# Two-layer attention, projection and neighbour-correlation convolution over eight images

A Trainium2 kernel in Tile, and a series of changes to it. Each change is traced through the code, then its result is given.

The kernel takes eight images of 768 channels by 32 x 32 pixels; iteration `b` interleaves the attention of image `b` with the correlations and convolution of image `b - 1`. A `Clock` object models engine times in Python and so decides the order in which instructions are emitted, while the framework adds slots and semaphores from the dependencies between tiles. `work_off` alternates attention steps, units of `rest` and the eight `gram` calls of the list `beside`. Each `gram` multiplies a block of 128 pixels by the image rows from that block on into a PSUM tile of tag `sm`; `out` copies it to a `win` tile and stores it to the DRAM tile `windowed`, with strides that let `diagonals` read the neighbours of all pixels back along diagonals. The softmax denominators of the last head pair are summed on TensorE, inverted on VectorE and multiplied into `self.ot` by `sum_up_last`.

## The inputs

The reference program's inputs, by name, type and shape:

~~~text
x: float32 [8, 768, 32, 32]
L0_conv_W_qkv: float32 [2304, 768]
L0_conv_W_proj: float32 [768, 768]
L0_conv_b_proj: float32 [768]
L1_conv_conv_w: float32 [768, 796]
L1_conv_conv_b: float32 [768]
~~~

## The kernel

This version passes the check below. Parts that the changes do not touch are left out, as marked.

~~~python
import concourse.bass as bass
import concourse.tile as tile
from concourse import bass_isa, mybir
from concourse._compat import with_exitstack
from concourse.masks import make_identity
F32 = mybir.dt.float32
AF = mybir.ActivationFunctionType
ALU = mybir.AluOpType
AX = mybir.AxisListType
PSUM = bass.MemoryType.PSUM
DRAM = bass.MemoryType.DRAM
P = 128
NB, C, H, W = 8, 768, 32, 32
N = H * W
J = C // P
NH, HD = 12, 64
HP = NH // 2
MT = N // P
HF = N // 2
GN_EPS = 1e-5
NORM_EPS2 = 1e-24
STEP = (33, 32, 31, 1)
RUNS = ((0, 0, 4), (31, -1, 3), (62, -2, 5), (93, -3, 7))
HW = W // 2
TALL, WIDE = MT // 2 + 3, HW + 3
AHEAD_OF = [o for first, _, count in RUNS for o in range(first, first + count)][1:]
NA = len(AHEAD_OF)
PAD = 99
SPAN = TALL * WIDE
WIN = SPAN + 3
PITCH = WIN + 3
ROW = PAD + N + PAD
NCORR = 28
PICKED = ((1, 1), (31, 1), (62, 2), (93, 3))
CHANNELS = [first + apart * n for first, apart in PICKED for n in range(3)]
NS = len(CHANNELS)
NCH = 2 * NS + 4
NROW = NA + 2
HH = NH // 2
JH = J // 2
KW = HH * HD
STEPS = 4
AHEAD, LAG = 3, 4
SUMMED = ((0, 3, 4, 5), (3, 4, 5))
KVBLOCKS = 5
TBLOCKS = 7
HELD = 12
TAIL = 0.0
EXP, SUM, STEP_US = 1.07, 1.15, 1.73
KV_US, T_US, CORR_US = 1.93, 2.58, 1.2
GRAM_US = 1.4
WARM, BRIDGE = 42, (3, 7)
BANK = {1: "x", 6: "x", 7: "x", 4: "x", 5: "y", 3: "y", 2: "z"}
FIRST, LAST = (1, 5, 2), (4, 3, 2)
PAIR = ((0, 1), (1, 1), (0, 5), (1, 5), (0, 6), (1, 6), (0, 3), (0, 7), (1, 7), (1, 3), (0, 4), (1, 4), (0, 2), (1, 2))
SINGLE = ((2, 1), (2, 5), (2, 6), (2, 3), (2, 7), (2, 2), (2, 4))
ORDER = (1, 5, 6, 3, 7, 4, 2)
QUADS = PAIR[:10] + ((0, 2),) + PAIR[10:12] + ((1, 2), (2, 5), (2, 1)) + SINGLE[2:]
FOUR = P // 4
LOWS = (
# ... lines 61 to 63 left out
OPENING = PAIR[:2] + PAIR[-2:] + PAIR[2:-2]
def conv_order(b):
    return QUADS if b < NB - 2 else (PAIR[:-2] if b == NB - 2 else PAIR) + SINGLE
def windows(ap, *dims):
    return bass.AP(tensor=ap.tensor, offset=ap.offset, ap=[list(d) for d in dims])
class Clock:
    def __init__(self):
        self.now, self.count, self.jobs = 0.0, 0, []
        self.act, self.rows, self.poll = 0.0, ([], []), lambda: None
        self.dve = 0.0
    def after(self, us, job):
        self.count += 1
        self.jobs.append((self.now + us, self.count, job))
    def after_dve(self, us, job):
        self.after(max(self.dve - self.now, 0.0) + us, job)
    def act_work(self, us, may, job, row=0):
        self.rows[row].append((us, may, job))
    def feed_act(self):
        while self.act <= self.now + 1.0:
            self.poll()
            firsts = [(row, row[0][1]()) for row in self.rows if row]
            can = [(max(at - self.act, 0.0) > 0.3, n) for n, (_, at) in enumerate(firsts) if at is not None]
            if not can:
                return
            row, at = firsts[min(can)[1]]
            us, _, job = row.pop(0)
            self.act = max(self.act, at, self.now - 2.0) + us
            job()
    def pass_time(self, us):
        until = self.now + us
        while True:
            self.feed_act()
            due = min(self.jobs, key=lambda j: j[:2], default=None)
            if due is None or due[0] > until:
                break
            self.jobs.remove(due)
            self.now = max(self.now, due[0])
            due[2]()
        self.now = until
        self.feed_act()
    def wait(self, *keys, ready):
        while not ready.issuperset(keys):
            self.pass_time(0.5)
    def settle(self):
        while self.jobs:
            self.pass_time(1.0)
class Vector:
    FIXED = {"tensor_tensor_reduce": 0.25, "bn_aggr": 0.4}
    PER_ELEMENT = {"reciprocal": 0.0062, "tensor_scalar": 0.0007, "memset": 0.0005}
    def __init__(self, engine, clock):
        self.engine, self.clock = engine, clock
# ... lines 115 to 128 left out
def two_layers(ctx, tc, x, wkv, wproj, bproj, wconv, wcorr, bconv, out):
    nc = tc.nc
    def pool(name, bufs, **kw):
        return ctx.enter_context(tc.tile_pool(name=name, bufs=bufs, **kw))
# ... lines 133 to 159 left out
    def work(shape, name):
        return wk.tile(shape, F32, tag="wk", name=name)
    def other(shape, name):
        return smp.tile(shape, F32, tag="sm", name=name)
    def small(name):
        return other([P, 512], name)
    xv = x.rearrange("b (p j) n -> b p j n", j=J)
    ov = out.rearrange("b (p j) n -> b p j n", j=J)
    def image_tile(pl, tag, name):
        return pl.tile([P, J, N], F32, tag=tag, name=name)
    def load(t, src, *queues):
        for j in range(J):
            (queues or (nc.sync,))[j % max(len(queues), 1)].dma_start(out=t[:, j, :], in_=src[:, j, :])
        return t
    def act_copy(us, to, at):
        nc.scalar.copy(to, at)
        clock.act = max(clock.act, clock.now) + us
    def kv_block(half, row, col):
        at = col * C + half * KW
        return wkv[:, row * JH : (row + 1) * JH, at : at + KW]
    def t_block(kind, row, col):
        w = wproj if kind == "p" else wconv
        return w[:, col * JH : (col + 1) * JH, row * JH : (row + 1) * JH, :]
    kv_sums = {(h, p): dconst.tile([P, JH, KW], F32, name=f"kvs{h}_{p}") for h in range(2) for p in (4, 5, 6, 7)}
    t_sums = {(k, p): dconst.tile([P, JH, JH, P], F32, name=f"ts{k}_{p}") for k in "pc" for p in (3, 5, 6, 7)}
    class WeightSums:
        def __init__(self, which, *queues):
            self.which = which
            flat = image_tile(fpool, "f", f"ws{which}").rearrange("p j n -> p (j n)")
            self.at = [flat[:, n * JH * KW : (n + 1) * JH * KW] for n in range(5)]
            for n in range(4):
                r, c = divmod(n, 2)
                queue = queues[n % len(queues)]
                if which in (0, 1):
                    queue.dma_start(out=self.at[n].rearrange("p (k m) -> p k m", k=JH), in_=kv_block(which, r, c))
                else:
                    to = self.at[n].rearrange("p (k m) -> p k m", k=JH)
                    queue.dma_start(out=to, in_=t_block(which, r, c).rearrange("p k i m -> p k (i m)"))
# ... lines 198 to 221 left out
    class KvStream:
        def __init__(self):
            self.keys = [
                (b, h, d, p)
                for b in range(NB) for h in range(2) for d in range(2) for p in ORDER if p in (1, 2) or b + h + d
            ]
            self.loaded, self.tiles, self.gone = 0, {}, set()
        def fill(self, most=None):
            while self.loaded < (most or len(self.keys)):
# ... lines 231 to 233 left out
                t = kvpool.tile([P, JH, KW], F32, tag="kv", name=f"kv{b}_{h}_{d}_{p}")
# ... lines 235 to 246 left out
    class TStream:
        def __init__(self):
            self.keys = []
            for b in range(NB + 1):
                for kind in ["c"] * (b > 0) + ["p"] * (b < NB):
                    self.keys += [(kind, g, p) for g, p in (conv_order(b - 1) if kind == "c" else LOWS)]
            at = len(self.keys) - len(PAIR + SINGLE)
            self.keys[at:at] = [("c", g, p) for g, p in PAIR[-2:]]
            self.loaded, self.tiles = 0, []
        def fill(self):
            if self.loaded < len(self.keys):
                kind, g, p = self.keys[self.loaded]
                t = wtpool.tile([P, JH, P], F32, tag="wt", name=f"wt{self.loaded}")
# ... lines 260 to 264 left out
        def take(self, kind, g, p):
            at = self.loaded - len(self.tiles)
            assert self.keys[at] == (kind, g, p)
            return self.tiles.pop(0)
    def halves(out, lhsT, rhs, start=True, stop=True, **kw):
        for at in (slice(0, HD), slice(HD, P)):
            nc.tensor.matmul(out[at], lhsT=lhsT[:, at], rhs=rhs, start=start, stop=stop, **kw)
    def turned(out, columns):
        nc.tensor.matmul(out, lhsT=columns, rhs=ident, start=True, stop=True)
    class Banks:
        def __init__(self):
            self.count, self.due, self.open, self.free = {"x": 0, "y": 0}, {}, {}, {}
# ... lines 277 to 280 left out
        def product(self, g, p, us, width, pairs, taken, home=None):
            self.close(*self.begin(g, p, width, pairs, home=home), us, taken)
        def begin(self, g, p, width, pairs, stop=True, between=None, apart=False, home=None):
# ... lines 284 to 292 left out
            elif p in FIRST:
# ... lines 294 to 297 left out
                t = (xbank if of == "x" else ybank).tile([P, width], F32, tag=of, name=f"{bank}{self.count[of]}")
# ... lines 299 to 321 left out
    ident = const.tile([P, P], F32, name="ident")
    make_identity(nc, ident)
    def two_banks(name):
        return [avp.tile([P, HF], F32, tag=f"av{hf}", name=f"{name}_{hf}") for hf in range(2)]
    warm = two_banks("warm")[0]
    def keep_warm(count):
        for n in range(count):
            nc.tensor.matmul(warm[:, 0:P], lhsT=ident, rhs=ident, start=True, stop=True)
    keep_warm(WARM)
    group = const.tile([P, P // 4, 4], F32, name="group")
# ... lines 332 to 338 left out
    mask = const.tile([P, NA + 1], F32, name="mask")
    aside = dconst.tile([P, HP // 2, MT, P], F32, name="aside")
    ones = const.tile([P, HD], F32, name="ones")
    nc.gpsimd.memset(ones, 1.0)
    neghalf = const.tile([P, 4], F32, name="neghalf")
    nc.gpsimd.memset(neghalf, -0.5)
    invs = [const.tile([P, HD], F32, name=f"invs{n}") for n in range(2)]
    for t in invs:
        nc.gpsimd.memset(t, 1.0)
    wcorr_sb = const.tile([P, J, P], F32, name="wcorr_sb")
    nc.gpsimd.memset(wcorr_sb, 0.0)
    cs = const.tile([P, 3, HF], F32, name="cs")
    nc.gpsimd.memset(cs, 0.0)
    bproj_sb = const.tile([P, J], F32, name="bproj_sb")
    bconv_sb = const.tile([P, J], F32, name="bconv_sb")
    nc.sync.dma_start(out=bproj_sb, in_=bproj)
    nc.sync.dma_start(out=bconv_sb, in_=bconv)
    rows = [dconst.tile([NROW, ROW], F32, name=f"rows{i}") for i in range(2)]
    windowed = [dconst.tile([MT, P * (PITCH + 2)], F32, name=f"windowed{i}") for i in range(2)]
    wins = [const.tile([P, WIN], F32, name=f"win{i}") for i in range(3)]
    for win in wins:
        nc.gpsimd.memset(win, 0.0)
    across = const.tile([W, NA], F32, name="across")
# ... lines 362 to 392 left out
    def gn_tile(name):
        return st.tile([P, 2 * J, 6], F32, tag="bn", bufs=2, name=name)
    def gn_stats(bn, t, j, hf):
        vector.bn_stats(out=bn[:, 2 * j + hf, :], in_=t[:, j, hf * HF : (hf + 1) * HF])
    class Norm:
        def __init__(self, bn, name):
            self.name = name
            self.mv = st.tile([P, 2], F32, tag="mv", bufs=2, name=f"mv{name}")
            vector.bn_aggr(out=self.mv, in_=bn)
        def means(self):
# ... lines 403 to 407 left out
            self.mean = st.tile([P, 1], F32, tag="mean", bufs=2, name=f"mean{name}")
            vector.tensor_copy(self.mean, pm[:, 0:1])
            d = st.tile([P, 1], F32, tag="d", name=f"d{name}")
            vector.tensor_tensor(d, mv[:, 0:1], self.mean, ALU.subtract)
            self.e = st.tile([P, 1], F32, tag="e", bufs=2, name=f"e{name}")
            vector.scalar_tensor_tensor(self.e, d, d, mv[:, 1:2], ALU.mult, ALU.add)
        def spreads(self):
# ... lines 415 to 419 left out
            ve = st.tile([P, 1], F32, tag="ve", name=f"ve{name}")
            vector.tensor_scalar(ve, pv[:, 0:1], GN_EPS, None, ALU.add)
            self.rstd = st.tile([P, 1], F32, tag="rstd", bufs=2, name=f"rstd{name}")
            nc.gpsimd.tensor_tensor(self.rstd, ve, neghalf[:, 0:1], ALU.pow)
        def apply_both(self, t, key):
            shift = st.tile([P, 1], F32, tag="shift", name=f"shift{self.name}")
# ... lines 426 to 455 left out
    def head_m2(bn, m2, name):
        d = st.tile([P, MT * HH], F32, tag="hd", name=f"hd{name}")
        s = st.tile([P, MT * HH], F32, tag="hs", name=f"hs{name}")
# ... lines 459 to 471 left out
    class KeysValues:
        def __init__(self, b, xn):
            self.b, self.xn = b, xn
            self.vt, self.staged = [], {}
            if xn is not None:
                self.place_values()
            self.nk, self.kdr, self.m2, self.vdr = [], [], [], []
            self.sums, self.part, self.bn, self.over = {}, {}, {}, False
        def place_values(self):
            self.vt = [vopool.tile([P, MT, 2, HD], F32, tag="vo", name=f"v{self.b}_{hp}") for hp in range(HP)]
# ... lines 482 to 484 left out
        def values_at(self, half, i, t):
            if self.vt:
                return self.vt[3 * half + i][:, t, :, :]
            if t not in self.staged:
                self.staged[t] = wtpool.tile([P, JH, P], F32, tag="wt", name=f"vs{t}")
            return self.staged[t][:, i, :].rearrange("p (e d) -> p e d", e=2)
        def units(self, half):
# ... lines 492 to 496 left out
            return out
        def block(self, g, row, col):
            t = 2 * g + row
            return self.xn[:, col * JH : (col + 1) * JH, t * P : (t + 1) * P]
        def make_sums(self, half, gs):
            for g in gs:
                self.sums[g] = sumpool.tile([P, 4, JH, P], F32, tag="s", name=f"s{self.b}_{half}_{g}")
# ... lines 504 to 512 left out
        def unit(self, half, d, n, g, p):
            b = self.b
            if n == 0:
                self.make_sums(half, (2 * d, 2 * d + 1))
            s = self.sums[g]
            a = {1: self.block(g, 0, 0), 2: self.block(g, 0, 1), 4: self.block(g, 1, 1)}
            a.update({5: s[:, 0], 6: s[:, 1], 7: s[:, 2], 3: s[:, 3]})
            w = kv_stream.tiles[b, half, d, p]
            pairs = [(a[p][:, k, :], w[:, k, :]) for k in range(JH)]
            taken = lambda ps: self.take(half, g, p, ps)
            if p == 2 and not b + half + d:
                ps = other([P, KW], f"z{g}")
                for k, (lhsT, rhs) in enumerate(pairs):
                    halves(ps, lhsT, rhs, start=k == 0, stop=k == len(pairs) - 1)
                later.after(KV_US + 0.1, lambda: taken(ps))
            else:
                banks.product(g, p, KV_US, KW, pairs, taken)
            if p not in [q for _, q in (PAIR if b + half + d else OPENING)[n + 1 :]]:
                kv_stream.done((b, half, d, p))
            if d == 1 and n == len(PAIR) - 1:
                self.over = half == 1
                later.after(KV_US + 0.5, lambda: later.after_dve(0.0, lambda: self.spread(half)))
        def stats(self, kind, half, t, src):
            if (kind, half) not in self.bn:
                self.bn[kind, half] = st.tile([P, MT * HH, 6], F32, tag=f"{kind}bn", name=f"{kind}bn{self.b}_{half}")
            for h in range(HH):
                vector.bn_stats(out=self.bn[kind, half][:, t * HH + h, :], in_=src(h))
        def take(self, half, g, p, ps):
# ... lines 541 to 546 left out
            if p == 1:
                self.part[g] = st.tile([P, KW], F32, tag="kpart", bufs=2, name=f"kp{self.b}_{half}_{g}")
# ... lines 549 to 568 left out
        def spread(self, half):
            b = self.b
            name = f"{b}_{half}"
            km2 = st.tile([P, HH, MT], F32, tag="km2", bufs=2, name=f"km2{name}")
            head_m2(self.bn["k", half], km2, f"k{name}")
            top = st.tile([P, HH], F32, tag="top", name=f"top{name}")
            vector.tensor_reduce(top, km2, AX.X, ALU.max)
            most = st.tile([P, HH], F32, tag="most", name=f"most{name}")
            nc.gpsimd.partition_all_reduce(most, top, P, bass_isa.ReduceOp.max)
            m2 = st.tile([P, HH, MT], F32, tag="vm2", bufs=4, name=f"vm2{name}")
            head_m2(self.bn["v", half], m2, f"v{name}")
            nk = st.tile([P, HH, MT], F32, tag="nk", bufs=4, name=f"nk{name}")
            kdr, vdr = [dpool.tile([HH, N], F32, tag=f"{kind}dr", name=f"{kind}dr{name}") for kind in "kv"]
            for of, new in ((self.m2, m2), (self.nk, nk), (self.kdr, kdr), (self.vdr, vdr)):
                of.append(new)
            def values():
                to_rows(m2, vdr, f"v{name}")
                ready.add(("v", b, half))
            def keys():
                for h in range(HH):
                    vector.tensor_scalar(
                        nk[:, h, :], km2[:, h, :], most[:, h : h + 1], HD ** -0.5 / (HD - 1) ** 2,
                        ALU.subtract, ALU.mult,
                    )
                ready.add(("nk", b, half))
                if not set(SUMMED[b > 0]).issuperset(range(3 * half, 3 * half + 3)):
                    later.after_dve(2.5 if (b, half) == (1, 0) else 0.5, rows)
            def rows():
                to_rows(nk, kdr, f"k{name}")
                ready.add(("k", b, half))
            more = 1.0 if b > 1 and half else 0.0
            later.after_dve((1.0 if b else 2.5) + more, values)
            later.after_dve((2.2 if b else 3.5) + more, keys)
    class Pair:
        def __init__(self, b, hp, kv, ot, before):
            half = hp // 3
            self.before, self.finished, self.first = before, False, []
            self.b, self.hp, self.half, self.vt, self.ot, self.kv = b, hp, half, kv.vt[hp], ot, kv
            self.summed = hp in SUMMED[b > 0]
            self.rows_at = {}
            self.over, self.rd_at, self.bk_free, self.out_at = False, None, False, None
            self.exs, self.bc, self.bk = {}, [], []
            self.passes = {"e": 0, "s": 0}
        def heads(self):
            return [(e, 2 * self.hp + e - HH * self.half) for e in range(2)]
        def rows(self, kind, e):
            pl, of = (bcpool, self.kv.vdr) if kind == "c" else (bkpool, self.kv.kdr)
            h = self.heads()[e][1]
            bc = pl.tile([P, N], F32, tag=f"b{kind}", name=f"b{kind}{self.b}_{self.hp}_{e}")
# ... lines 618 to 621 left out
        def exponentials(self, t):
            self.exs[t] = []
            for e, h in self.heads():
                ex = expool.tile([P, N], F32, tag="ex", name=f"ex{self.b}_{self.hp}_{e}_{t}")
# ... lines 626 to 628 left out
        def denominators(self, t, e):
            if t == 0 and e == 0:
                self.sums = st.tile([P, 2, MT], F32, tag="sums", bufs=2, name=f"sums{self.b}_{self.hp}")
            h = self.heads()[e][1]
            junk = denpool.tile([P, N], mybir.dt.bfloat16, tag="den", name=f"junk{self.b}_{self.hp}_{e}_{t}")
# ... lines 634 to 642 left out
        def products(self, t):
# ... lines 644 to 654 left out
            if self.summed:
                before = list(self.first)
                if t == 0:
                    self.acc = [bkpool.tile([P, N], F32, tag="bk", name=f"acc{self.b}_{self.hp}_{e}") for e in range(2)]
# ... lines 659 to 668 left out
        def evacuate(self):
            for hf in range(2):
                act_copy(0.55, self.ot[:, hf * HF : (hf + 1) * HF], self.av[hf])
            self.out_at = clock.act
        def ones_products(self, den):
            for at in range(4):
                e, hf = divmod(at, 2)
                nc.tensor.matmul(
                    den[at * 32 : (at + 1) * 32, :], lhsT=ones[:, 0:32], rhs=self.acc[e][:, hf * HF : (hf + 1) * HF],
                    start=True, stop=True,
                )
        def sum_up(self):
            b, hp = self.b, self.hp
            den = other([P, HF], f"den{b}_{hp}")
            self.ones_products(den)
            self.bk_free = True
            inv = st.tile([P, 2 * MT], F32, tag="inv", bufs=2, name=f"inv{b}_{hp}")
            dr = [dpool.tile([2, N], F32, tag=f"den{n}", name=f"den{n}_{b}_{hp}") for n in range(2)]
            def out():
                ds = denpool.tile([P, HF], F32, tag="den", name=f"ds{b}_{hp}")
                act_copy(0.55, ds, den)
                for at in range(4):
                    nc.sync.dma_start(
                        out=dr[0][at // 2 : at // 2 + 1, at % 2 * HF : (at % 2 + 1) * HF], in_=ds[32 * at : 32 * at + 1, :]
                    )
                later.after(6.0, spread)
            def spread():
                nc.sync.dma_start(out=inv, in_=dr[0].rearrange("e (p n) -> (e p) n", n=2 * MT))
                later.after(4.0, invert)
            def invert():
                vector.reciprocal(inv, inv)
                later.after_dve(0.2, to_rows)
            def to_rows():
                nc.sync.dma_start(out=dr[1].rearrange("e (p n) -> (e p) n", n=2 * MT), in_=inv)
                later.after(4.0, load)
            def load():
                self.load_inverses([dr[1][e : e + 1, :] for e in range(2)])
            later.after(1.3, out)
        def load_inverses(self, rows):
            if self.before and not self.before.finished:
                return later.after(0.5, lambda: self.load_inverses(rows))
            self.rd = rdpool.tile([P, N], F32, tag="rd", name=f"rd{self.b}_{self.hp}")
            for e in range(2):
                nc.sync.dma_start(out=self.rd[e * HD : (e + 1) * HD, :], in_=windows(rows[e], (0, HD), (1, N)))
            self.rd_at = clock.now + {HP // 2: 8.0, HP - 2: 12.0}.get(self.hp, 14.0)
            self.try_finish()
        def sum_up_last(self):
            dens = []
            for hf in (1, 0):
                at = slice(hf * HF, (hf + 1) * HF)
                den = other([P, HF], f"den{self.b}_{self.hp}_{hf}")
                for e in range(2):
                    nc.tensor.matmul(
                        den[e * HD : (e + 1) * HD, :], lhsT=ones, rhs=self.acc[e][:, at], start=True, stop=True
                    )
                dens.append(den)
            rd, q = self.acc[0], HF // 2
            def invert(n):
                first = (1 - n // 2) * HF + n % 2 * q
                vector.reciprocal(rd[:, first : first + q], dens[n // 2][:, n % 2 * q : (n % 2 + 1) * q])
                if n < 3:
                    later.after_dve(1.5 if self.b else 0.0, lambda: invert(n + 1))
                if n % 2:
                    later.after(max(clock.dve, self.out_at) - clock.now, lambda: half(1 - n // 2))
            def half(hf):
                at = slice(hf * HF, (hf + 1) * HF)
                vector.tensor_tensor(self.ot[:, at], self.ot[:, at], rd[:, at], ALU.mult)
                ready.add(("upper", self.b))
                if not hf:
                    self.finished = True
                    ready.add(("ot", self.b, self.hp))
            later.after(1.2 if self.b else 0.0, lambda: invert(0))
        def invert(self):
            self.inv = invs[self.hp % 2]
            vector.reciprocal(self.inv[:, 0 : 2 * MT], self.sums.rearrange("p e t -> p (e t)"))
            later.after_dve(3.5, self.spread)
        def spread(self):
            b, hp = self.b, self.hp
            pt = small(f"it{b}_{hp}")
            turned(pt[0:HD, 0:P], self.inv)
            row = work([2 * MT, P], f"ir{b}_{hp}")
            vector.tensor_copy(row, pt[0 : 2 * MT, 0:P])
            dr = dpool.tile([2 * MT, P], F32, tag="inv", name=f"di{b}_{hp}")
            nc.sync.dma_start(out=dr, in_=row)
            later.after(4.0, lambda: self.load_inverses([dr[e * MT : e * MT + 1, :] for e in range(2)]))
        def try_finish(self):
            if self.over and self.rd_at is not None:
                later.after(max(STEP_US + 1.5, self.rd_at - clock.now), self.finish)
        def finish(self):
            vector.tensor_tensor(self.ot, self.ot, self.rd, ALU.mult)
            self.finished = True
            self.bk_free = True
            ready.add(("ot", self.b, self.hp))
    class Attention:
        def __init__(self, b, kv, ots):
            self.b, self.kv = b, kv
            self.pairs = []
            for hp in range(HP):
                self.pairs.append(Pair(b, hp, kv, ots[hp], self.pairs[-1] if hp else None))
            self.made = self.done = self.summed = 0
            self.free_at = []
            clock.poll = self.load_rows
            for pair in self.pairs:
                for t in range(MT):
                    self.exp_work(pair, t)
                for e in range(2):
                    for t in range(MT):
                        self.sum_work(pair, t, e)
# ... lines 777 to 783 left out
        def skip(self):
            self.summed += 0.5
# ... lines 786 to 813 left out
        def over(self):
            return self.done == HP * MT
# ... lines 816 to 838 left out
    class Wide:
        def __init__(self, kind, name, acc, bias, operand, finished, more=None):
            self.kind, self.name, self.acc, self.bias = kind, name, acc, bias
            self.operand, self.finished, self.more, self.held = operand, finished, more, []
            self.joined, self.home, self.alone = [], None, None
        def place(self, i, hf):
            return self.acc[:, i, hf * HF : (hf + 1) * HF]
        def unit(self, g, p, between=None):
            w = t_stream.take(self.kind, g, p)
            pairs = [(w[:, k, :], self.operand(p, k)) for k in range(JH)]
            taken = lambda ps: self.take(g, p, ps)
            more = self.more(g, p) if self.more else None
            if more is None:
                banks.product(g, p, T_US, HF, pairs, taken, self.home if g == 2 else None)
            else:
                apart = (g, p) == (0, 2) and self.joined[:1] == [4]
                self.held.append((*banks.begin(g, p, HF, pairs, stop=False, between=between, apart=apart), taken, *more))
                if len(self.held) == (self.joined[0] if self.joined else 2):
                    if len(self.joined) == 1 and self.alone:
                        later.after(T_US + CORR_US, self.alone(len(self.held)))
                    self.joined = self.joined[1:]
                    self.join()
            t_stream.fill()
        def join(self):
# ... lines 863 to 869 left out
            self.held = []
        def take(self, g, p, ps):
            i = g + (JH if p in (5, 7, 4) else 0)
            hf = 1 if p in (5, 6, 3, 7) else 0
# ... lines 874 to 881 left out
        def units(self):
            return [(T_US, (), lambda g=g, p=p: self.unit(g, p)) for g, p in LOWS]
    class TokenSums:
        def __init__(self, name, low, high, third=None):
            self.low, self.high = low, high
            self.name = name
            self.third = third or [a[:, HF:] for a in low]
        def place(self, n):
            return sumpool.tile([P, JH, HF], F32, tag="s", name=f"t{n}{self.name}")
        def first(self):
            self.t1 = self.place(1)
            for k in range(JH):
# ... lines 894 to 900 left out
        def thirds(self):
            for k in range(JH):
                vector.tensor_tensor(self.third[k], self.high[k][:, HF:], self.low[k][:, HF:], ALU.subtract)
        def fourth(self):
            self.t4 = self.place(4)
            for k in range(JH):
                vector.tensor_tensor(self.t4[:, k, :], self.high[k][:, :HF], self.t2[:, k, :], ALU.subtract)
        def operand(self, p, k):
            if p in (5, 6, 4):
                return getattr(self, {5: "t1", 6: "t2", 4: "t4"}[p])[:, k, :]
            return {
                1: self.low[k][:, :HF], 7: self.third[k], 3: self.high[k][:, HF:], 2: self.high[k][:, :HF]
            }[p]
    class Corr:
        def __init__(self, b, f):
            self.b, self.f, self.turned = b, f, {}
        def turn(self, t):
            last = self.b == NB - 1
            pl, tag = (expool, "ex") if last else (turnpool, "turn")
            flat = pl.tile([P, N if last else J * P], F32, tag=tag, name=f"turn{self.b}_{t}")[:, : J * P]
            self.turned[t] = flat.rearrange("p (j s m) -> p j s m", j=J, s=2)
            to = flat.rearrange("p (j s y x) -> p j s y x", j=J, s=2, x=HW)
            rows = self.f[:, :, t * P : (t + 1) * P].rearrange("p j (y s x) -> p j y s x", y=4, s=2)
            for side in range(2):
                if last:
                    act_copy(0.5, to[:, :, side], rows[:, :, :, side, :])
                else:
                    half = rows[:, :, :, side, :]
                    nc.gpsimd.tensor_tensor(to[:, :, side], half, windows(ones, ones.ap[0], (0, J), (HW, 4), (1, HW)), ALU.mult)
        def gram(self, t):
            b = self.b
            tall = min(TALL, H - 4 * t)
            n = tall * WIDE
            if t not in self.turned:
                self.turn(t)
            block = self.turned[t]
            ps = other([P, SPAN], f"gr{b}_{t}")
            for j in range(J):
                image = self.f[:, j, :].rearrange("p (y x) -> p y x", x=W)
                for side in range(2):
                    left = side * (HW - 3)
                    nc.tensor.matmul(
                        ps[side * HD : (side + 1) * HD, :n].rearrange("p (y x) -> p y x", x=WIDE),
                        lhsT=block[:, j, side, :],
                        rhs=image[:, 4 * t : 4 * t + tall, left : left + WIDE],
                        start=j == 0, stop=j == J - 1,
                    )
            for ahead in range(t + 1, min(t + (3 if b == NB - 1 else 2), MT)):
                if ahead not in self.turned:
                    self.turn(ahead)
            def out():
                win = wins[t % 2 if t < MT - 1 else 2]
                if b < NB - 1:
                    vector.tensor_copy(win[:, :n], ps[:, :n])
                else:
                    act_copy(0.3, win[:, :n], ps[:, :n])
                for side in range(2):
                    to = windowed[b % 2][t : t + 1, side * (HD * PITCH + HD - 3) :]
                    nc.sync.dma_start(
                        out=windows(to, (HW * PITCH - 3, 4), (PITCH, HW), (1, WIN)), in_=win[side * HD : (side + 1) * HD, :]
                    )
                if t % 4 == 3:
                    later.after(4.0, lambda: self.diagonals(t // 4))
            later.after(GRAM_US + 0.25, out)
        def diagonals(self, hf):
            b = self.b
            dd = st.tile([P, 4, NA + 1], F32, tag="dd", bufs=2, name=f"dd{b}_{hf}")
            at = 0
            for down, (_, right, count) in enumerate(RUNS):
                nc.sync.dma_start(
                    out=dd[:, :, at : at + count],
                    in_=windows(
                        windowed[b % 2][4 * hf : 4 * hf + 1, down * WIDE + right :],
                        (PITCH + 1, P), (P * (PITCH + 2), 4), (1, count),
                    ),
                )
                at += count
            later.after(6.0, lambda: self.scale(hf, dd))
        def scale(self, hf, dd):
            b = self.b
            m = st.tile([P, 4], F32, tag="m", name=f"m{b}_{hf}")
            vector.tensor_scalar(m, dd[:, :, 0], NORM_EPS2, None, ALU.max)
            rn = st.tile([P, 4], F32, tag="rn", name=f"rn{b}_{hf}")
            nc.gpsimd.tensor_tensor(rn, m, neghalf, ALU.pow)
            def columns():
                dn = st.tile([P, 4, NROW], F32, tag="dn", name=f"dn{b}_{hf}")
                vector.tensor_copy(dn[:, :, 0], rn)
                for q in range(4):
                    vector.scalar_tensor_tensor(dn[:, q, 1:NROW], dd[:, q, :], rn[:, q : q + 1], mask, ALU.mult, ALU.mult)
                later.after_dve(0.7 if b else 5.0, lambda: to_dram(dn))
            def to_dram(dn):
                pt = small(f"ct{b}_{hf}")
                columns, over = dn.rearrange("p q r -> p (q r)"), 4 * NROW - HD
                turned(pt[0:HD, 0:P], columns[:, 0:HD])
                turned(pt[HD:P, 0:P], columns[:, over:])
                cr = work([P, P], f"cr{b}_{hf}")
                vector.tensor_copy(
# ... lines 998 to 1006 left out
        def gather(self):
            b, r = self.b, rows[self.b % 2]
            u = cs.rearrange("p a n -> p (a n)")[0:NCH, 0:N]
            v = uvpool.tile([NCH, N], F32, tag="uv", name=f"v{b}")
# ... lines 1011 to 1027 left out
    class Conv:
        def __init__(self, b, f, acc, after):
            self.b, self.f, self.acc, self.after = b, f, acc, after
            self.early, self.then = False, None
            self.apart = [] if b < NB - 1 else [(i, hf) for i in (0, 3, 1, 4, 2, 5) for hf in range(2)]
            self.alone = [(J - 1, 1)] if b < NB - 1 else []
            self.parts = {(i, hf, "f") for i in range(J) for hf in range(2)} | {(*q, "c") for q in self.apart + self.alone}
            self.sums = TokenSums(f"f{b}", [f[:, k, :] for k in range(JH)], [f[:, JH + k, :] for k in range(JH)])
        def sizes(self):
            return [4, 4, 3] if self.b < NB - 2 else [2, 2, 2, 3] if self.b == NB - 2 else []
# ... lines 1038 to 1043 left out
        def residual(self, n):
            nc.sync.dma_start(out=self.acc[:, n, :], in_=x1_dram[self.b][:, n, :])
# ... lines 1046 to 1049 left out
        def start(self):
# ... lines 1051 to 1053 left out
            if self.b == NB - 1:
                self.sums.third = [expool.tile([P, N], F32, tag="ex", name=f"t3_{k}")[:, :HF] for k in range(JH)]
# ... lines 1056 to 1087 left out
        def unit(self, g, p):
            self.wide.unit(g, p)
            if (g, p) == (2, 7) and self.then:
                later.after(T_US + 2.0, self.then)
        def set_aside(self):
            first, second, third = [
                kvpool.tile([P, JH, KW], F32, tag="kv", name=f"held{n}")
# ... lines 1095 to 1097 left out
            def copy(to, at):
                one = windows(ones, ones.ap[0], (0, HF // HD), (1, HD))
                to, at = [a.rearrange("p (n d) -> p n d", d=HD) for a in (to, at)]
                nc.gpsimd.tensor_tensor(to, at, one, ALU.mult)
            self.high = [first[:, 0, :], first[:, 1, :], second[:, 0, :]]
            self.low = {g: third[:, g, :] for g in range(2)}
            for k in range(JH):
                copy(self.high[k], self.f[:, JH + k, :HF])
            for g in range(2):
                copy(self.low[g], self.acc[:, g, :HF])
            def operand(p, k):
                return self.high[k]
            self.wide.aside = operand
            inside = self.wide.place
            self.wide.place = lambda i, hf: self.low[i] if i < 2 and hf == 0 else inside(i, hf)
        def corr_units(self):
            return [
                (CORR_US, (("cs", self.b),), lambda n=n: self.corr(self.apart[n : n + 4])) for n in range(0, len(self.apart), 4)
            ]
        def corr(self, parts):
            some = [other([P, HF], f"cc{self.b}_{i}_{hf}") for i, hf in parts[:2]]
            for n, (ps, (i, hf)) in enumerate(zip(some + two_banks(f"av{self.b}_{parts[0][0]}"), parts)):
                at = slice(n * FOUR, n * FOUR + NCH)
                nc.tensor.matmul(ps, lhsT=wcorr_sb[at, i, :], rhs=cs[at, hf, :], start=True, stop=True)
                later.after(1.0, lambda i=i, hf=hf, ps=ps: self.corr_taken(i, hf, ps))
        def corr_taken(self, i, hf, ps):
            to = self.acc[:, i, hf * HF : (hf + 1) * HF]
            vector.tensor_tensor(to, ps, to, ALU.add)
            self.done(i, hf, "c")
        def done(self, i, hf, part):
            self.parts.remove((i, hf, part))
            if not any(q[:2] == (i, hf) for q in self.parts):
                at = slice(hf * HF, (hf + 1) * HF)
                nc.sync.dma_start(out=ov[self.b, :, i, at], in_=self.wide.place(i, hf))
            if not self.parts:
                later.after(9.0, self.after)
    x1_dram = {}
    def remaining(beside):
        while beside:
            next_to(beside)
    def next_to(beside):
        if beside and ready.issuperset(beside[0][1]):
            us, _, unit = beside.pop(0)
            unit()
            clock.pass_time(us)
    def work_off(rest, attention=None, beside=()):
        while rest or (attention and not attention.over()):
            if attention and not attention.over():
                clock.feed_act()
                if attention.can_run():
                    next_to(beside)
                    attention.run()
                    next_to(beside)
                    continue
                if ("v", attention.b, 1) in ready and sum(r[0] for r in rest) <= TAIL:
                    clock.pass_time(0.5)
                    continue
            if rest and ready.issuperset(rest[0][1]):
                us, _, unit = rest.pop(0)
                unit()
# ... lines 1158 to 1160 left out
    def turn_first():
        start_corr(0)
        later.after(6.0, lambda: ready.add("turned"))
    def project(b, ots, held=None):
        f = first_f[0] if b == 0 else layer1[b - 1][0]
# ... lines 1166 to 1168 left out
        if b + 1 < NB:
            x1_dram[b] = dpool.tile([P, J, N], F32, tag="x1", name=f"x1d{b}")
        left = {(i, hf) for i in range(J) for hf in range(2)}
        def finished(i, hf):
            gn_stats(bn, f, i, hf)
            left.remove((i, hf))
            if b + 1 < NB and (i, 1 - hf) not in left:
                nc.sync.dma_start(out=x1_dram[b][:, i, :], in_=f[:, i, :])
            if not left:
# ... lines 1178 to 1222 left out
    def load_image(b):
        images.append(load(image_tile(xnpool, "xn", f"xn{b}"), xv[b]))
# ... lines 1225 to 1236 left out
    def sum_weights(which, wait, apart=3.0):
        for n, step in enumerate(WeightSums(which, nc.sync).steps(vector, nc.sync)):
            later.after(wait + apart * n, step)
    def load_first_f():
        first_f.append(load(image_tile(fpool, "f", "f0"), xv[0]))
    def load_second():
        raw = load(image_tile(fpool, "f", "raw1"), xv[1])
        later.after(14.0, lambda: first_norm(1, raw, 1.2, lambda norm: second.append((raw, norm))))
    def apply_second(part):
# ... lines 1246 to 1251 left out
        if part:
            later.after_dve(2.0, lambda: ready.add(("xn", 1)))
            later.after(2.0, lambda: sum_weights("c", 14.0))
            later.after(45.0, load_first_f)
    def fill_t(count):
        for n in range(count):
            later.after(1.0 * n, t_stream.fill)
    def start_corr(b):
        corrs.append(Corr(b, layer1[b][0]))
        corrs[-1].turn(0)
    second, corrs = [], []
    later.after(26.0, lambda: sum_weights(1, 9.0, 1.5))
    later.after(50.0, lambda: sum_weights("p", 14.0))
# ... lines 1265 to 1267 left out
    for b in range(NB + 1):
        rest, attention, ots, beside = [], None, None, []
        if b < NB:
            ots = [v.rearrange("p t r d -> p (t r d)") for v in kv.vt]
# ... lines 1272 to 1275 left out
        if b:
            has_f = ("f", b - 1),
            if b > 1:
                clock.wait(*has_f, ready=ready)
            f, acc = layer1[b - 1] if b > 1 else first_f * 2
            corr = corrs.pop() if 1 < b < NB else Corr(b - 1, f) if b == NB else None
            conv = Conv(
                b - 1, f, images[b] if b < NB else acc, (lambda b=b: next_image(b + 1)) if b + 1 < NB else lambda: None
            )
            if b < NB:
                def low_residual(b=b, f=f):
                    for n in range(JH):
                        later.after(1.5 * n, lambda n=n: nc.sync.dma_start(out=f[:, n, :], in_=xv[b, :, n, :]))
                conv.then = low_residual
            grams = [(GRAM_US if t < MT - 1 else 0.9, has_f if b > 1 else has_f + ("turned",), lambda t=t: (corr or corrs[0]).gram(t)) for t in range(MT)]
            first, start = (0.0, has_f, conv.sums.first), (0.0, (), conv.start)
            if b < NB:
                beside = grams
                for n in (3, 7) if b > 1 else (7, 11, 15):
                    rest.insert(n, (0.0, has_f, lambda: next_to(beside)))
                rest.insert(len(rest) - 4, (0.0, has_f, lambda: remaining(beside)))
                rest.insert(len(rest) - 4, first)
                rest += [start] + conv.units()
                if b == NB - 1:
                    rest.insert(len(rest) - 3, (0.0, (), conv.set_aside))
            else:
                units, parts = conv.units(), conv.corr_units()
                rest += [first, start] + units[:2] + grams + units[2:17]
                for n, unit in enumerate(units[17:]):
                    rest += parts[n : n + 1] + [unit]
        else:
# ... lines 1307 to 1309 left out
            rest += [(0.0, (), lambda: fill_t(TBLOCKS - 3))]
        work_off(rest, attention, beside)
        assert not beside
        if b < NB:
            project(b, ots, conv.wide if b == NB - 1 else None)
# ... lines 1315 to 1326 left out
def kernel(**inputs):
# ... lines 1328 to 1347 left out
    args = [
        nc.dram_tensor(k, v.shape, mybir.dt.from_np(v.dtype), kind="ExternalInput").ap() for k, v in arrays.items()
    ]
    args.append(nc.dram_tensor("out_0_dram", (NB, C, N), F32, kind="ExternalOutput").ap())
# ... lines 1352 to 1356 left out
~~~

## The check

Each version is built for the chip and then run in the instruction-level simulator with its race detector on. The run must end, and the outputs must be finite and agree with the reference within bounds. A version can fail by a data race (a PSUM bank conflict among them), a semaphore race, a deadlock, NaN or inf, wrong values, a read of memory that it has not written, or a refusal by the build. The simulator fills memory that was never written with NaN and refuses most reads of bytes that still belong to an earlier tile. Tile gives a tile its slot at its first write; tiles of one tag take their slots in the order in which the code first writes them, while other ready work may be reordered; a deadlock over slots is found when the kernel is built.

## Change 1, to the kernel above

~~~diff
--- before.py
+++ after.py
@@ -929,20 +929,21 @@
                     nc.gpsimd.tensor_tensor(to[:, :, side], half, windows(ones, ones.ap[0], (0, J), (HW, 4), (1, HW)), ALU.mult)
         def gram(self, t):
             b = self.b
-            tall = min(TALL, H - 4 * t)
-            n = tall * WIDE
+            n = min(TALL, H - 4 * t) * WIDE
             if t not in self.turned:
                 self.turn(t)
             block = self.turned[t]
             ps = other([P, SPAN], f"gr{b}_{t}")
             for j in range(J):
                 image = self.f[:, j, :].rearrange("p (y x) -> p y x", x=W)
-                for side in range(2):
-                    left = side * (HW - 3)
+                for at in range(4):
+                    side, low = at // 2, at % 2 * 2
+                    left, first = side * (HW - 3), 4 * t + low
+                    tall = min(low + 5, n // WIDE)
                     nc.tensor.matmul(
-                        ps[side * HD : (side + 1) * HD, :n].rearrange("p (y x) -> p y x", x=WIDE),
-                        lhsT=block[:, j, side, :],
-                        rhs=image[:, 4 * t : 4 * t + tall, left : left + WIDE],
+                        ps[at * FOUR : (at + 1) * FOUR, low * WIDE : tall * WIDE].rearrange("p (y x) -> p y x", x=WIDE),
+                        lhsT=block[:, j, side, low * HW : (low + 2) * HW],
+                        rhs=image[:, first : 4 * t + tall, left : left + WIDE],
                         start=j == 0, stop=j == J - 1,
                     )
             for ahead in range(t + 1, min(t + (3 if b == NB - 1 else 2), MT)):
~~~

The change replaces the two 64-partition products per `j` in `gram` with four 32-partition ones, each writing only columns `low * WIDE : tall * WIDE` of `ps`. Two things are to be checked: whether each `lhsT` slice of `block` lands on the partitions of `ps` that its pixels held before, and whether every element of `ps[:, :n]` that `out` copies into `win` has been written.

`n` is 7 * 19 = 133 for `t` below 7, so `tall = min(low + 5, n // WIDE)` is 5 for `low` 0 and 7 for `low` 2. `lhsT=block[:, j, side, low * HW : (low + 2) * HW]` takes pixels 0:32 or 32:64 of a side. The TensorE page of the Trainium skill gives the product as lhsT.T @ rhs, so these become the 32 output partitions from `at * FOUR`. Pixel (side, y, x) stays on partition side * 64 + y * 16 + x.

Partitions 0:32 and 64:96 are written in columns 0:95 only, and partitions 32:64 and 96:128 in columns 38:133 only. For the first block of the first image `out` runs `vector.tensor_copy(win[:, :n], ps[:, :n])` over all 133 columns. `ps` has tag `sm`, which the `den` tiles share, so its unwritten bytes still belong to earlier tiles and the read is refused.

On a chip every in-image neighbour would still come from a written column: y 0 and 1 reach column 94 at most, y 2 and 3 begin at 38.

Verdict: it reads memory that it has not written, or goes out of bounds.

Result: the version read memory that it had not written, or went out of bounds.

~~~text
RuntimeError: Attempt to read data for psum tensor gr0_0_2853 (id: 83) accessed memory that's potentially conflicting with
  - den0_5_1_2420 (line 163, id: 67)
  - pmb0_2693 (line 163, id: 77)
~~~

## Change 2, to the kernel above

~~~diff
--- before.py
+++ after.py
@@ -23,6 +23,7 @@
 RUNS = ((0, 0, 4), (31, -1, 3), (62, -2, 5), (93, -3, 7))
 HW = W // 2
 TALL, WIDE = MT // 2 + 3, HW + 3
+SHORT = 2 + 3
 AHEAD_OF = [o for first, _, count in RUNS for o in range(first, first + count)][1:]
 NA = len(AHEAD_OF)
 PAD = 99
@@ -929,7 +930,7 @@
                     nc.gpsimd.tensor_tensor(to[:, :, side], half, windows(ones, ones.ap[0], (0, J), (HW, 4), (1, HW)), ALU.mult)
         def gram(self, t):
             b = self.b
-            tall = min(TALL, H - 4 * t)
+            last, tall = t == MT - 1, min(SHORT, H - 4 * t)
             n = tall * WIDE
             if t not in self.turned:
                 self.turn(t)
@@ -937,12 +938,13 @@
             ps = other([P, SPAN], f"gr{b}_{t}")
             for j in range(J):
                 image = self.f[:, j, :].rearrange("p (y x) -> p y x", x=W)
-                for side in range(2):
-                    left = side * (HW - 3)
+                for at in range(4):
+                    side, low = at // 2, at % 2
+                    left, first = side * (HW - 3), 4 * t + (0 if last else 2 * low)
                     nc.tensor.matmul(
-                        ps[side * HD : (side + 1) * HD, :n].rearrange("p (y x) -> p y x", x=WIDE),
-                        lhsT=block[:, j, side, :],
-                        rhs=image[:, 4 * t : 4 * t + tall, left : left + WIDE],
+                        ps[at * FOUR : (at + 1) * FOUR, :n].rearrange("p (y x) -> p y x", x=WIDE),
+                        lhsT=block[:, j, side, low * FOUR : (low + 1) * FOUR],
+                        rhs=image[:, first : first + tall, left : left + WIDE],
                         start=j == 0, stop=j == J - 1,
                     )
             for ahead in range(t + 1, min(t + (3 if b == NB - 1 else 2), MT)):
@@ -954,10 +956,13 @@
                     vector.tensor_copy(win[:, :n], ps[:, :n])
                 else:
                     act_copy(0.3, win[:, :n], ps[:, :n])
-                for side in range(2):
-                    to = windowed[b % 2][t : t + 1, side * (HD * PITCH + HD - 3) :]
+                size, count, down = (WIN, 4, 0) if last else (SHORT * WIDE + 3, 2, 2 * (HW * PITCH - 3 + WIDE))
+                for first in range(0, P, count * HW):
+                    side, low = divmod(first, HD)
+                    to = windowed[b % 2][t : t + 1, side * (HD * PITCH + HD - 3) + (down if low else 0) :]
                     nc.sync.dma_start(
-                        out=windows(to, (HW * PITCH - 3, 4), (PITCH, HW), (1, WIN)), in_=win[side * HD : (side + 1) * HD, :]
+                        out=windows(to, (HW * PITCH - 3, count), (PITCH, HW), (1, size)),
+                        in_=win[first : first + count * HW, :size],
                     )
                 if t % 4 == 3:
                     later.after(4.0, lambda: self.diagonals(t // 4))
~~~

The change computes each Gram block in four 32-partition products of at most `SHORT` image rows and stores the shorter windows to `windowed` at offsets shifted by `down`. Two things are to be checked: whether every element that `diagonals` reads from `windowed` is one the shorter windows write, and whether the `down` offset matches the image row `first` from which each quadrant of `ps` starts.

Pixel side * 64 + y * 16 + x is read by `diagonals` in steps of `PITCH + 1`, while its window is stored with steps `PITCH`, `HW * PITCH - 3` and `HD * PITCH + HD - 3`. The read therefore falls at column (y + rows down) * 19 + x + 3 * side + right of a window counted from row `4 * t`. In a short window y counts from its own pair, so it is 0 or 1: the columns run from 0 to 4 * 19 + 21 = 97, and `SHORT * WIDE + 3` stores 98. Columns 95 to 97 keep the zeros of `nc.gpsimd.memset(win, 0.0)`. For `t` 7 the largest column is 6 * 19 + 21 = 135 and `WIN` is 136.

`down` is two y strides plus 2 * 19 columns. The products with `low` 1 start at `4 * t + 2`, two rows of 19 columns later, so both shifts agree; for `last` both are 0. Each quadrant of `ps` is written in all `n` columns. The PSUM page of the Trainium skill makes accumulation groups in different quadrants of one bank independent, so the four interleaved sums stand.

Verdict: it passes the check.

Result: the version passed the check.

## Change 3, on top of change 2

~~~diff
--- before.py
+++ after.py
@@ -49,7 +49,7 @@
 TAIL = 0.0
 EXP, SUM, STEP_US = 1.07, 1.15, 1.73
 KV_US, T_US, CORR_US = 1.93, 2.58, 1.2
-GRAM_US = 1.4
+GRAM_US, TURN_US = 1.08, 2.3
 WARM, BRIDGE = 42, (3, 7)
 BANK = {1: "x", 6: "x", 7: "x", 4: "x", 5: "y", 3: "y", 2: "z"}
 FIRST, LAST = (1, 5, 2), (4, 3, 2)
@@ -71,7 +71,7 @@
     def __init__(self):
         self.now, self.count, self.jobs = 0.0, 0, []
         self.act, self.rows, self.poll = 0.0, ([], []), lambda: None
-        self.dve = 0.0
+        self.dve = self.turned = 0.0
     def after(self, us, job):
         self.count += 1
         self.jobs.append((self.now + us, self.count, job))
@@ -714,23 +714,26 @@
             self.rd_at = clock.now + {HP // 2: 8.0, HP - 2: 12.0}.get(self.hp, 14.0)
             self.try_finish()
         def sum_up_last(self):
-            dens = []
-            for hf in (1, 0):
-                at = slice(hf * HF, (hf + 1) * HF)
-                den = other([P, HF], f"den{self.b}_{self.hp}_{hf}")
+            den = other([P, HF], f"den{self.b}_{self.hp}")
+            self.ones_products(den)
+            inv = denpool.tile([P, HF], F32, tag="den", name=f"li{self.b}")
+            rd, q = self.acc[0], HF // 2
+            def spread(hf, n):
+                at = slice(n * q, (n + 1) * q)
                 for e in range(2):
-                    nc.tensor.matmul(
-                        den[e * HD : (e + 1) * HD, :], lhsT=ones, rhs=self.acc[e][:, at], start=True, stop=True
-                    )
-                dens.append(den)
-            rd, q = self.acc[0], HF // 2
+                    group = inv[(2 * e + hf) * 32 : (2 * e + hf + 1) * 32, at]
+                    for row in (e * HD, e * HD + 32):
+                        act_copy(0.36, rd[row : row + 32, hf * HF + n * q : hf * HF + (n + 1) * q], group)
             def invert(n):
-                first = (1 - n // 2) * HF + n % 2 * q
-                vector.reciprocal(rd[:, first : first + q], dens[n // 2][:, n % 2 * q : (n % 2 + 1) * q])
-                if n < 3:
-                    later.after_dve(1.5 if self.b else 0.0, lambda: invert(n + 1))
-                if n % 2:
-                    later.after(max(clock.dve, self.out_at) - clock.now, lambda: half(1 - n // 2))
+                at = slice(n * q, (n + 1) * q)
+                vector.reciprocal(inv[:, at], den[:, at])
+                spread(1, n)
+                if not n:
+                    return later.after_dve(0.0, lambda: invert(1))
+                later.after(max(clock.dve + 0.9, self.out_at) - clock.now, lambda: half(1))
+                spread(0, 0)
+                spread(0, 1)
+                later.after(clock.dve + 7.0 - clock.now, lambda: half(0))
             def half(hf):
                 at = slice(hf * HF, (hf + 1) * HF)
                 vector.tensor_tensor(self.ot[:, at], self.ot[:, at], rd[:, at], ALU.mult)
@@ -934,6 +937,7 @@
             n = tall * WIDE
             if t not in self.turned:
                 self.turn(t)
+            clock.turned = clock.now + GRAM_US + TURN_US
             block = self.turned[t]
             ps = other([P, SPAN], f"gr{b}_{t}")
             for j in range(J):
@@ -1292,11 +1296,11 @@
                     for n in range(JH):
                         later.after(1.5 * n, lambda n=n: nc.sync.dma_start(out=f[:, n, :], in_=xv[b, :, n, :]))
                 conv.then = low_residual
-            grams = [(GRAM_US if t < MT - 1 else 0.9, has_f if b > 1 else has_f + ("turned",), lambda t=t: (corr or corrs[0]).gram(t)) for t in range(MT)]
+            grams = [(GRAM_US if t < MT - 1 else 0.87, has_f if b > 1 else has_f + ("turned",), lambda t=t: (corr or corrs[0]).gram(t)) for t in range(MT)]
             first, start = (0.0, has_f, conv.sums.first), (0.0, (), conv.start)
             if b < NB:
                 beside = grams
-                for n in (3, 7) if b > 1 else (7, 11, 15):
+                for n in (3, 7) if b > 1 else (7,) + tuple(range(12, 30, 2)):
                     rest.insert(n, (0.0, has_f, lambda: next_to(beside)))
                 rest.insert(len(rest) - 4, (0.0, has_f, lambda: remaining(beside)))
                 rest.insert(len(rest) - 4, first)
~~~

The change has `sum_up_last` take reciprocals of one packed `den` and spread them by ScalarE copies, retimes the grams, spaces them differently for the first image, and records `clock.turned`. Two things are to be checked: whether `spread` fills each half of `rd` from the matching quadrants of `inv` before `half` multiplies by it, and whether the new order of `gram` calls leaves tile slots free of deadlock.

`ones_products` splits `at` by `divmod(at, 2)`, so quadrant 2 * e + hf of `den` holds 32 equal rows: the sums of head `e` over half `hf`. `invert(0)` and `invert(1)` put columns 0:256 and 256:512 into `inv`. `spread(hf, n)` copies that quadrant to rows `e * HD` and `e * HD + 32`, columns hf * 512 + n * 256 on, which are all 64 rows of head `e`. `spread(1, 0)` and `spread(1, 1)` are emitted before the job `half(1)`, and both `spread(0, ...)` calls before `half(0)`, so each multiplication depends on finished copies.

A `gram` tile `ps` is released by the copy in `out`. That copy waits for its own products and for the last store out of the same `win`, which waits for an earlier `ps` and for loads of an earlier image. `den` is released by the reciprocal of `invert(1)` into the `inv` that `invert(0)` has placed, and the other `sm` tiles whose readers are printed are read into tiles of other tags. By data, none of these releases needs an `sm` tile first written later, so moving the calls likely closes no circle. `gram(t)` reads its block before it calls `turn(t + 1)`, so a `turn` slot waits only for earlier code. `next_to` does not test `clock.turned`.

Verdict: it passes the check.

Result: the version passed the check.

## Change 4, to the kernel above

~~~diff
--- before.py
+++ after.py
@@ -713,23 +713,26 @@
             self.rd_at = clock.now + {HP // 2: 8.0, HP - 2: 12.0}.get(self.hp, 14.0)
             self.try_finish()
         def sum_up_last(self):
-            dens = []
-            for hf in (1, 0):
-                at = slice(hf * HF, (hf + 1) * HF)
-                den = other([P, HF], f"den{self.b}_{self.hp}_{hf}")
+            den = other([P, HF], f"den{self.b}_{self.hp}")
+            self.ones_products(den)
+            inv = denpool.tile([P, HF], F32, tag="den", name=f"li{self.b}")
+            rd, q = self.acc[0], HF // 2
+            def spread(hf, n):
+                at = slice(n * q, (n + 1) * q)
                 for e in range(2):
-                    nc.tensor.matmul(
-                        den[e * HD : (e + 1) * HD, :], lhsT=ones, rhs=self.acc[e][:, at], start=True, stop=True
-                    )
-                dens.append(den)
-            rd, q = self.acc[0], HF // 2
+                    group = inv[(2 * e + hf) * 32 : (2 * e + hf + 1) * 32, at]
+                    for row in (e * HD, e * HD + 32):
+                        act_copy(0.36, rd[row : row + 32, hf * HF + n * q : hf * HF + (n + 1) * q], group)
             def invert(n):
-                first = (1 - n // 2) * HF + n % 2 * q
-                vector.reciprocal(rd[:, first : first + q], dens[n // 2][:, n % 2 * q : (n % 2 + 1) * q])
-                if n < 3:
-                    later.after_dve(1.5 if self.b else 0.0, lambda: invert(n + 1))
-                if n % 2:
-                    later.after(max(clock.dve, self.out_at) - clock.now, lambda: half(1 - n // 2))
+                at = slice(n * q, (n + 1) * q)
+                vector.reciprocal(inv[:, at], den[:, at])
+                spread(1, n)
+                if not n:
+                    return later.after_dve(0.0, lambda: invert(1))
+                later.after(max(clock.dve + 0.9, self.out_at) - clock.now, lambda: half(1))
+                spread(0, 0)
+                spread(0, 1)
+                later.after(clock.dve + 7.0 - clock.now, lambda: half(0))
             def half(hf):
                 at = slice(hf * HF, (hf + 1) * HF)
                 vector.tensor_tensor(self.ot[:, at], self.ot[:, at], rd[:, at], ALU.mult)
~~~

The change has `sum_up_last` form all denominators in one `den` tile through `ones_products`, invert them into `inv`, and copy them into `rd` on ScalarE. Two things are to be checked: whether `inv` can take its `denpool` slot in the order of first writes under tag `den`, and whether each quadrant of `inv` reaches the rows and columns of `rd` that `half` multiplies into `self.ot`.

`inv` is 512 fp32 values, 2048 bytes a partition, the same as the 1024 bf16 values of `junk` and the 512 fp32 values of `ds`. Its first write is the reciprocal in `invert(0)`. A `ds` tile is written and read by its four DMAs inside one `out` job, so its release does not wait for `inv`. Between `invert(0)` and `invert(1)` `inv` is held, but what remains reads `den` and `inv` and writes `inv` and `self.acc[0]`, all already in their slots. Nothing there asks for a slot of tag `den`, so later tiles of that tag wait for work that can proceed.

Quadrant 2 * e + hf of `den` comes from `self.acc[e]`, half `hf`. Four calls of `spread` make 16 copies of 32 x 256, exactly the 128 x 1024 of `rd`; head `e` fills rows e * 64 to e * 64 + 63. The SBUF page of the Trainium skill gives each operand its own start address, so the shift in partitions is expressible. The copies overwrite `self.acc[0]` only after `ones_products` has read it, by tracked dependence, and both come before the matching `half`.

Verdict: it passes the check.

Result: the version passed the check.

## Change 5, on top of change 2

~~~diff
--- before.py
+++ after.py
@@ -49,7 +49,7 @@
 TAIL = 0.0
 EXP, SUM, STEP_US = 1.07, 1.15, 1.73
 KV_US, T_US, CORR_US = 1.93, 2.58, 1.2
-GRAM_US = 1.4
+GRAM_US, TURN_US = 1.08, 2.3
 WARM, BRIDGE = 42, (3, 7)
 BANK = {1: "x", 6: "x", 7: "x", 4: "x", 5: "y", 3: "y", 2: "z"}
 FIRST, LAST = (1, 5, 2), (4, 3, 2)
@@ -71,7 +71,7 @@
     def __init__(self):
         self.now, self.count, self.jobs = 0.0, 0, []
         self.act, self.rows, self.poll = 0.0, ([], []), lambda: None
-        self.dve = 0.0
+        self.dve = self.turned = 0.0
     def after(self, us, job):
         self.count += 1
         self.jobs.append((self.now + us, self.count, job))
@@ -934,6 +934,7 @@
             n = tall * WIDE
             if t not in self.turned:
                 self.turn(t)
+            clock.turned = clock.now + GRAM_US + TURN_US
             block = self.turned[t]
             ps = other([P, SPAN], f"gr{b}_{t}")
             for j in range(J):
@@ -1139,9 +1140,10 @@
     x1_dram = {}
     def remaining(beside):
         while beside:
+            clock.turned = 0.0
             next_to(beside)
     def next_to(beside):
-        if beside and ready.issuperset(beside[0][1]):
+        if beside and ready.issuperset(beside[0][1]) and clock.now >= clock.turned:
             us, _, unit = beside.pop(0)
             unit()
             clock.pass_time(us)
@@ -1292,11 +1294,11 @@
                     for n in range(JH):
                         later.after(1.5 * n, lambda n=n: nc.sync.dma_start(out=f[:, n, :], in_=xv[b, :, n, :]))
                 conv.then = low_residual
-            grams = [(GRAM_US if t < MT - 1 else 0.9, has_f if b > 1 else has_f + ("turned",), lambda t=t: (corr or corrs[0]).gram(t)) for t in range(MT)]
+            grams = [(GRAM_US if t < MT - 1 else 0.87, has_f if b > 1 else has_f + ("turned",), lambda t=t: (corr or corrs[0]).gram(t)) for t in range(MT)]
             first, start = (0.0, has_f, conv.sums.first), (0.0, (), conv.start)
             if b < NB:
                 beside = grams
-                for n in (3, 7) if b > 1 else (7, 11, 15):
+                for n in (3, 7) if b > 1 else (7,) + tuple(range(12, 30, 2)):
                     rest.insert(n, (0.0, has_f, lambda: next_to(beside)))
                 rest.insert(len(rest) - 4, (0.0, has_f, lambda: remaining(beside)))
                 rest.insert(len(rest) - 4, first)
~~~

The change shortens `GRAM_US`, holds each gram in `next_to` until `clock.turned`, and offers the first image's grams at more points of `rest`. Two things are to be checked: whether `remaining` empties `beside` whatever `clock.turned` holds and whichever keys `ready` has, and whether the resulting order of first writes lets every `sm` and `turn` tile obtain a slot.

`remaining` writes `clock.turned = 0.0` before every `next_to`, and `clock.now` starts at 0.0 and only grows, so the new comparison is true there. For `b` above 1 a gram's keys are `has_f`, which the `rest` entry holding `remaining` itself demands. For `b` 1 the key `"turned"` is wanted too. Until it arrives no gram is issued, `clock.turned` is still 0.0 and the added `rest` entries take 0.0, so its arrival is not moved against `remaining`, whose loop has that key test in the version it starts from. Each call then pops one of eight grams.

A gram's `ps` is first written by its products and released by the copy in `out`. That copy waits for those products and for the last store from the same `win`, which waits for an earlier `ps` and for loads of an earlier image; nothing in the chain takes an `sm` slot later. For images 0 to 6 `gram(t)` emits every read of block `t` before `turn(t + 1)`, so the new `turn` tile waits only for code that stands before it. The other `sm` tiles whose readers are printed are read into tiles of other tags, so by data the calls, placed among attention steps as here, likely close no circle of slots.

Verdict: it passes the check.

Result: the version passed the check.

## Change 6, on top of change 3

~~~diff
--- before.py
+++ after.py
@@ -1143,9 +1143,10 @@
     x1_dram = {}
     def remaining(beside):
         while beside:
+            clock.turned = 0.0
             next_to(beside)
     def next_to(beside):
-        if beside and ready.issuperset(beside[0][1]):
+        if beside and ready.issuperset(beside[0][1]) and clock.now >= clock.turned:
             us, _, unit = beside.pop(0)
             unit()
             clock.pass_time(us)
@@ -1296,11 +1297,11 @@
                     for n in range(JH):
                         later.after(1.5 * n, lambda n=n: nc.sync.dma_start(out=f[:, n, :], in_=xv[b, :, n, :]))
                 conv.then = low_residual
-            grams = [(GRAM_US if t < MT - 1 else 0.87, has_f if b > 1 else has_f + ("turned",), lambda t=t: (corr or corrs[0]).gram(t)) for t in range(MT)]
+            grams = [(GRAM_US if t < MT - 1 else 0.9, has_f if b > 1 else has_f + ("turned",), lambda t=t: (corr or corrs[0]).gram(t)) for t in range(MT)]
             first, start = (0.0, has_f, conv.sums.first), (0.0, (), conv.start)
             if b < NB:
                 beside = grams
-                for n in (3, 7) if b > 1 else (7,) + tuple(range(12, 30, 2)):
+                for n in (3, 7) if b > 1 else (7, 11, 15):
                     rest.insert(n, (0.0, has_f, lambda: next_to(beside)))
                 rest.insert(len(rest) - 4, (0.0, has_f, lambda: remaining(beside)))
                 rest.insert(len(rest) - 4, first)
~~~

The change makes `next_to` hold a gram until `clock.turned`, has `remaining` clear that time, and restores the last gram's 0.9 and the insertion points `(7, 11, 15)`. Two things are to be checked: whether every entry of `beside` is issued before `work_off` returns, and whether the code order of `gram` calls among attention steps and `sum_up_last` lets all tiles obtain slots.

`rest` holds the entry `(0.0, has_f, lambda: remaining(beside))`, and `work_off` loops while `rest` is not empty, so `remaining` runs before it returns. Inside, `clock.turned = 0.0` makes the time test true. For `b` above 1 the key test repeats `has_f`. For `b` 1 the key `"turned"` is added; before it is there no gram has set `clock.turned`, and the entries at 7, 11 and 15 do nothing, so the key reaches `remaining` at the same unit as in the version it starts from. Each pass pops one of the eight grams.

In `sum_up_last` `den` is held from `ones_products` to the reciprocal of `invert(1)`. A `ps` first written in between can wait for it, but that reciprocal reads `den` and writes `inv`, placed since `invert(0)`, and needs no later `sm` tile. A `ps` itself is freed by the copy in `out`, which waits for its products and an earlier store of its `win`. For images 0 to 6 `turn(t + 1)` follows the products that read block `t`. By data, none of these releases needs an `sm` or `turn` tile first written later, so slots are likely released in turn.

Verdict: it passes the check.

Result: the version passed the check.

## Change 7, on top of change 3

~~~diff
--- before.py
+++ after.py
@@ -942,13 +942,12 @@
             ps = other([P, SPAN], f"gr{b}_{t}")
             for j in range(J):
                 image = self.f[:, j, :].rearrange("p (y x) -> p y x", x=W)
-                for at in range(4):
-                    side, low = at // 2, at % 2
-                    left, first = side * (HW - 3), 4 * t + (0 if last else 2 * low)
+                for side in range(2):
+                    left = side * (HW - 3)
                     nc.tensor.matmul(
-                        ps[at * FOUR : (at + 1) * FOUR, :n].rearrange("p (y x) -> p y x", x=WIDE),
-                        lhsT=block[:, j, side, low * FOUR : (low + 1) * FOUR],
-                        rhs=image[:, first : first + tall, left : left + WIDE],
+                        ps[side * HD : (side + 1) * HD, :n].rearrange("p (y x) -> p y x", x=WIDE),
+                        lhsT=block[:, j, side, :],
+                        rhs=image[:, 4 * t : 4 * t + tall, left : left + WIDE],
                         start=j == 0, stop=j == J - 1,
                     )
             for ahead in range(t + 1, min(t + (3 if b == NB - 1 else 2), MT)):
@@ -1143,9 +1142,10 @@
     x1_dram = {}
     def remaining(beside):
         while beside:
+            clock.turned = 0.0
             next_to(beside)
     def next_to(beside):
-        if beside and ready.issuperset(beside[0][1]):
+        if beside and ready.issuperset(beside[0][1]) and clock.now >= clock.turned:
             us, _, unit = beside.pop(0)
             unit()
             clock.pass_time(us)
~~~

The change returns `gram` to two 64-partition products per `j`, all starting at image row `4 * t` with `tall` rows, and gates `next_to` on `clock.turned`. Two things are to be checked: whether `remaining` drains `beside` under the new gate, and whether the rows held in each 32-partition part of `win` are those that the `down` offset in `out` assigns to them in `windowed`.

`remaining` sets `clock.turned = 0.0` before each `next_to`, so the time test holds there. The key test is the one in the version it starts from, and before the first gram `clock.turned` is 0.0, so the gate moves no key. The eight grams are popped.

For `t` 0 to 6 `tall` is 5, and both products take `image[:, 4 * t : 4 * t + tall, ...]` for all 64 partitions of a side. Partitions 32:64 and 96:128, the pixels with y 2 and 3, therefore hold rows `4 * t` to `4 * t + 4` from column 0. `out` stores these partitions at `down`, two y strides plus 38 columns, a place where column 0 means row `4 * t + 2`. Where `diagonals` looks for an image row it meets the row two above.

So `dd[:, :, 0]`, meant as a pixel's squared norm, is its product with the pixel two rows up. Where that is negative, `ALU.max` leaves 1e-24 and the power -0.5 gives 1e12. `columns` multiplies the pixel's correlations by it, and wrong values enter the convolution.

Verdict: it gives wrong values.

Result: the version gave wrong values.

~~~text
output 0 (8, 768, 32, 32): relative error 6.833e+23 (under 2e-2 is asked for); farthest at (4, 273, 14, 0): -1.4855726781174055e+25 for -0.6205518245697021
~~~
